# A change to a kernel

A Trainium2 kernel in raw Bass. Each change is traced through the code before it is run; then its result is given, and at the end why.

## The inputs

From the reference program:

~~~python
kernel_name = 'mk_decoder_preln_d1_seqx_r4_0e5453'
~~~

The reference program's inputs, by name, type and shape:

~~~text
x: float32 [8, 512, 256]
ctx_1024: float32 [8, 512, 256]
L0_attn_W_A: float32 [16, 256]
L0_attn_W_V: float32 [256, 256]
L0_attn_W_O: float32 [256, 256]
L0_attn_b_O: float32 [256]
L0_xattn_WK: float32 [256, 256]
L0_xattn_WV: float32 [256, 256]
L0_xattn_WQ: float32 [256, 256]
L0_ffn_router_w: float32 [256, 16]
L0_ffn_wg_r: float32 [16, 256, 64]
L0_ffn_wu_r: float32 [16, 256, 64]
L0_ffn_wd_r: float32 [16, 64, 256]
L0_ffn_wg_s: float32 [2, 256, 128]
L0_ffn_wu_s: float32 [2, 256, 128]
L0_ffn_wd_s: float32 [2, 128, 256]
~~~

## The kernel

This version passes the check below. Parts that the changes do not touch are left out, as marked.

~~~python
from contextlib import ExitStack
import concourse.bass as bass
from concourse import mybir
P = 128
ALU = mybir.AluOpType
ACT = mybir.ActivationFunctionType
AX = mybir.AxisListType
F32 = mybir.dt.float32
F16 = mybir.dt.float16
BF16 = mybir.dt.bfloat16
U32 = mybir.dt.uint32
I32 = mybir.dt.int32
B, S, E = 8, 512, 256
H, D = 16, 16
NE, MR = 16, 64
C = S // P
K2 = E // P
NSH = 2
PAIRS = NE * MR // P
MID = NSH + PAIRS
# ... lines 21 to 24 left out
SLOTS = 3
X_H = 256.0
X_W = 64.0
# ... lines 28 to 30 left out
X_QK = 1024.0
X_Q = 256.0
X_VX = 16.0
# ... lines 34 to 42 stand in the diff
    def at(self, n, count):
        return n * self.per_round + (count + self.before)
# ... lines 45 to 50 left out
        self.ready, self.taken = Signal(ready, n, n), Signal(taken, n, n)
    def bank(self, use):
        return self.banks[self.order.index(use) % 2]
    def is_ready(self, it, use):
        return self.ready.at(it, self.order.index(use) + 1)
    def was_ready(self, it, use):
        return self.ready.at(it, self.order.index(use) + 1 - len(self.order))
    def is_taken(self, it, use):
        return self.taken.at(it, self.order.index(use) + 1)
    def is_free(self, it, use):
        return self.taken.at(it, self.order.index(use) - 1)
    def reach(self, eng, signal, it, use=None):
        key = (id(eng), signal is self.ready)
        at = self.reached.get(key, 0)
# ... lines 65 to 72 left out
    def take(self, dve, it, use):
        self.reach(dve, self.taken, it, use)
# ... lines 75 to 77 left out
def three_passes(pe, out, stationary, moving, start, stop, **kw):
    pe.matmul(out, stationary[0], moving[0], start=start, stop=False, **kw)
    pe.matmul(out, stationary[0], moving[1], start=False, stop=False, **kw)
    return pe.matmul(out, stationary[1], moving[0], start=False, stop=stop, **kw)
def decoder_layer(nc, x, ctxT, wa, wv, wo, bo, wq, wk, wvx, rw, gu_s, wd_s, gu_r, wd_r, out):
    with ExitStack() as ctx:
        def sb(name, shape, dt=F32):
            return ctx.enter_context(nc.sbuf_tensor(name, shape, dt))
        def bank(name, shape=(P, 512), dt=F32):
            return ctx.enter_context(nc.psum_tensor(name, list(shape), dt))
        def sem(name):
            return ctx.enter_context(nc.semaphore(name))
        def sig(name, per_batch, before=0):
            return Signal(sem(name), per_batch, before)
# ... lines 92 to 99 stand in the diff
        w_gu = sb("w_gu", [P, 2, K2, 2 * MID * P], F16)
        w_d = sb("w_d", [P, 2, MID, E], F16)
# ... lines 102 to 109 left out
        b_o = sb("b_o", [P, E])
# ... lines 111 to 123 left out
        cT_in = sb("cT_in", [P, K2, S])
        cT = sb("cT", [P, 2, K2, S], F16)
        mix = sb("mix", [P, C, E])
        mixT = sb("mixT", [P, 2, K2, S], F16)
        vx = sb("vx", [P, 2, C, E], F16)
        qT = sb("qT", [P, 2, K2, S], F16)
        x_res = sb("x_res", [P, C, E])
        h2 = sb("h2", [P, C, E])
        h2T = sb("h2T", [P, 2, K2, S], F16)
# ... lines 133 to 138 left out
        probT = sb("probT", [P, 2, 2, S], F16)
        h3 = sb("h3", [P, C, E])
        x_out = sb("x_out", [P, C, E])
        h3T = sb("h3T", [P, 2, K2, S], F16)
        logit = sb("logit", [P, C, NE])
# ... lines 144 to 160 left out
        mid = sb("mid", [P, 2, SLOTS, S], F16)
# ... lines 162 to 165 left out
        loads = [
            ("wa", wa, w_a, K2, H),
            ("wv", wv, w_v, K2, E),
            ("wq", wq, w_q, K2, E),
            ("wk", wk, w_k, K2, E),
            ("wvx", wvx, w_vx, K2, E),
# ... lines 172 to 179 left out
        EARLY, MIDDLE = names.index("wk") + 1, names.index("rw")
        borrowed = {"gu_s": (x_out, 0), "wd_s": (h3, 0), "wo": (h3, 2), "wvx": (x_res, 0)}
        stage = sb("stage", [P, sum(k * n for name, _, _, k, n in loads if name not in borrowed)])
        staged, at = {}, 0
        for name, _, _, k, n in loads:
# ... lines 185 to 187 left out
            else:
                flat = stage[:, at:at + k * n]
# ... lines 190 to 200 stand in the diff
        w_lo = sem("w_lo")
        qk_product = sem("qk_product")
        qk_hi = sem("qk_hi")
        qk_lo = sem("qk_lo")
        const_made = sem("const_made")
        pads_stored = sem("pads_stored")
# ... lines 207 to 213 stand in the diff
        stats_done = [sig(f"stats_done{n}", 1) for n in range(3)]
        aggr_done = [sig(f"aggr_done{n}", 1) for n in range(3)]
        eps_added = [sig(f"eps_added{n}", 1) for n in range(3)]
        rstd_done = [sig(f"rstd_done{n}", 1) for n in range(3)]
# ... lines 218 to 224 stand in the diff
        mixT_hi = sig("mixT_hi", 2)
        z_maxed = sig("z_maxed", 2)
        z_exped = sig("z_exped", 1)
# ... lines 228 to 239 stand in the diff
        prob_scaled = sig("prob_scaled", C)
# ... lines 241 to 256 left out
        y_taken = sig("y_taken", 1, 2)
        def hold(eng, signal, value):
            eng.wait_ge(signal.sem, value)
            eng.sem_inc(held[eng.engine], 1)
        def backwards(row):
            return row.rearrange("p (c t) -> p c t", t=P)[:, :, ::-1]
        def parts(t, *index):
            return [t[(slice(None), a, *index)] for a in range(2)]
        def iterations(eng, iteration, start=1):
# ... lines 266 to 269 left out
            with eng.Fori(2, B - 1) as it:
                iteration(it, True, True, True, True)
# ... lines 272 to 277 stand in the diff
            def load_x(b):
# ... lines 279 to 298 stand in the diff
                    sp.dma_start(z_dram[it, :, PAD:ZROW].rearrange("(a h) s -> h a s", a=2),
                                 z_parts[:]).then_inc(z_stored.sem, 16)
                if d:
                    sp.wait_ge(turned.taken.sem, turned.is_taken(it, "combT"))
                    sp.dma_start(comb_dram, combT[:]).then_inc(comb_stored.sem, 16)
                    sp.wait_ge(comb_stored.sem, comb_stored.at(it - 2, 16))
                    for at in range(0, PAIRS, PAIRS // 2):
                        for g in range(2):
                            rows_of = bass.AP(comb_dram.tensor, comb_dram.offset + (2 * at + g) * S,
# ... lines 308 to 313 stand in the diff
                        sp.wait_ge(pads_stored, 16)
                    if m:
                        sp.wait_ge(mix_ready.sem, mix_ready.at(it - 1, 2))
                    for a in range(2):
# ... lines 318 to 327 stand in the diff
            iteration(0, True, False, False, True)
            iteration(1, True, True, False, True)
            sp.wait_ge(w_lo, len(loads))
# ... lines 331 to 333 left out
        def _(pool):
# ... lines 335 to 344 left out
            pool.tensor_copy(expert_no[:], expert_no_i[:]).then_inc(const_made, 1)
# ... lines 346 to 352 stand in the diff
                hold(pool, aggr_done[n], aggr_done[n].at(b, 1))
                pool.tensor_scalar(var_eps[n][:], mean_var[n][:, :, 1], EPS, X_H ** -2, ALU.add,
                                   ALU.mult).then_inc(eps_added[n].sem, 1)
                pool.wait_ge(eps_added[n].sem, eps_added[n].at(b, 1))
                pool.tensor_tensor(rstd[n][:], var_eps[n][:], minus_half[:], ALU.pow).then_inc(rstd_done[n].sem, 1)
            def part_mid(b, j):
                pool.wait_ge(mid_hi.sem, mid_hi.at(b, j + 1))
                pool.tensor_tensor(mid[:, 1, j % SLOTS], gated[:, j % SLOTS], mid[:, 0, j % SLOTS],
                                   ALU.subtract).then_inc(mid_split.sem, 1)
            def add_bias(b):
                pool.wait_ge(bo_loaded, 16)
# ... lines 364 to 375 stand in the diff
                    hold(pool, score.taken, score.is_taken(it, "z"))
                    pool.tensor_scalar(z_norm[:], z_exp[:], z_rsum[:], X_Z, ALU.mult, ALU.mult)\
# ... lines 378 to 388 left out
                if f and m:
                    pool.wait_ge(rows.taken.sem, rows.is_taken(it, "o2"))
                    add_bias(it)
# ... lines 392 to 402 stand in the diff
        @block.scalar
        def _(act):
            act.sem_inc(mix_taken.sem, 2)
            act.sem_inc(y_stored.sem, 16)
            def part_weights(some):
                for n in some:
                    name, _, dst, _, _ = loads[n]
# ... lines 410 to 416 left out
            def part_turned(it, b, dst, hi, use, scale=1.0, reverse=False):
                for k in range(K2):
                    act.wait_ge(turned.ready.sem, turned.is_ready(it, f"{use}.{k}"))
                    src = turned.bank(f"{use}.{k}")[:]
                    act.activation(dst[:, 0, k], backwards(src) if reverse else src, ACT.Copy,
                                   scale=scale).then_inc(hi.sem, 1)
            def take_mix(b, g):
                act.wait_ge(mix_ready.sem, mix_ready.at(b, g + 1))
                act.activation(mix[:, :, P * g:P * g + P].rearrange("p c (h d) -> p h c d", d=D),
                               wide[:, g].rearrange("p (h c d) -> p h c d", c=C, d=D),
                               ACT.Copy, scale=X_MIX / (X_Z * X_V)).then_inc(mix_taken.sem, 1)
            def part_values(it, b, c):
# ... lines 429 to 443 stand in the diff
                act.activation(prob[:, c % 2, 0:n], score.bank(f"s{c}")[:, 0:n], ACT.Exp, bias=s_bias[:, c:c + 1],
                               scale=1 / (X_Q * X_H), accum_out=s_sum[:, c:c + 1]).then_inc(prob_ready.sem, 1)
            def part_prob(it, b, c):
                act.wait_ge(turned.ready.sem, turned.is_ready(it, f"pt{c}"))
                n = P * (c + 1)
                act.activation(probT[:, 0, c % 2, 0:n], turned.bank(f"pt{c}")[:, 0:n], ACT.Copy,
                               scale=X_P).then_inc(probT_hi.sem, 1)
            def tanh(it, b, j):
                act.wait_ge(mid_split.sem, mid_split.at(b, j + 1 - SLOTS))
                act.wait_ge(score.ready.sem, score.is_ready(it, f"g{j}"))
                act.activation(gated[:, j % SLOTS], score.bank(f"g{j}")[:], ACT.Tanh,
                               scale=0.5 / (X_H * X_W)).then_inc(tanh_done.sem, 1)
            def part_mid(b, j):
# ... lines 457 to 466 stand in the diff
                    act.wait_ge(shifted.sem, shifted.at(it - 2, 2))
                    act.activation(e2[:], e2_in[:], ACT.Exp).then_inc(l_exped.sem, 1)
                    act.activation(l_exp[:], l_shift[:], ACT.Exp).then_inc(l_exped.sem, 1)
                if m:
# ... lines 471 to 506 stand in the diff
                    part_mid(it - 2, MID - 1)
                if n:
                    part_turned(it, it + 1, h1T, h1T_hi, "h1", reverse=True)
            part_weights(range(EARLY))
# ... lines 511 to 516 stand in the diff
        @block.vector
        def _(dve):
            turned.begin(dve, turned.taken, "h1.0")
            for banks in (score, rows):
# ... lines 521 to 527 stand in the diff
                    name, _, dst, _, _ = loads[n]
                    dve.wait_ge(w_hi, n + 1)
                    dve.scalar_tensor_tensor(dst[:, 1], staged[name], X_W, dst[:, 0], ALU.mult,
                                             ALU.subtract).then_inc(w_lo, 1)
# ... lines 532 to 536 left out
            def statistics(n, src, blocks):
                for c in blocks:
                    last = dve.bn_stats(stats[n][:, c], src[:, c])
                return last
# ... lines 541 to 554 left out
            def part_turned(it, b, dst, hi, use, reverse=False):
                for k in range(K2):
                    turned.take(dve, it, f"{use}.{k}")
                    dve.wait_ge(hi.sem, hi.at(b, k + 1))
                    src = turned.bank(f"{use}.{k}")[:]
                    dve.tensor_tensor(dst[:, 1, k], backwards(src) if reverse else src, dst[:, 0, k],
                                      ALU.subtract).then_inc(turned.taken.sem, 1)
            def part_values(it, b, c):
                rows.take(dve, it, f"v{c}")
                dve.wait_ge(val_hi.sem, val_hi.at(b, c // 2 + 1))
# ... lines 565 to 576 stand in the diff
                dve.reduce_max(s_nmax[:, c:c + 1], score.bank(f"s{c}")[:, 0:P * (c + 1)], AX.X,
# ... lines 578 to 581 left out
            def score_sum(it, b, c):
                dve.wait_ge(prob_ready.sem, prob_ready.at(b, c + 1))
                dve.tensor_scalar(s_scaled[:, c:c + 1], s_sum[:, c:c + 1], X_P * X_VX, None,
                                  ALU.mult).then_inc(prob_scaled.sem, 1)
                dve.wait_ge(prob_scaled.sem, prob_scaled.at(b, c + 1))
                dve.reciprocal(s_rsum[:, c:c + 1], s_scaled[:, c:c + 1]).then_inc(score.taken.sem, 1)
            def part_prob(it, b, c):
                turned.take(dve, it, f"pt{c}")
                dve.wait_ge(probT_hi.sem, probT_hi.at(b, c + 1))
                n = P * (c + 1)
                dve.scalar_tensor_tensor(probT[:, 1, c % 2, 0:n], turned.bank(f"pt{c}")[:, 0:n], X_P,
                                         probT[:, 0, c % 2, 0:n], ALU.mult, ALU.subtract).then_inc(turned.taken.sem, 1)
            def attended(it, c):
                rows.take(dve, it, f"p{c}")
                dve.wait_ge(score.taken.sem, score.is_taken(it, f"s{c}"))
                dve.wait_ge(rows.ready.sem, rows.is_ready(it, f"p{c}"))
                dve.scalar_tensor_tensor(x_res[:, c], rows.bank(f"p{c}")[:, 0:E], s_rsum[:, c:c + 1], x_res[:, c],
                                         ALU.mult, ALU.add).then_inc(rows.taken.sem, 1)
# ... lines 600 to 619 left out
                dve.wait_ge(rows.ready.sem, rows.is_ready(it, "logit"))
                dve.tensor_scalar(logit[:], rows.bank("logit")[:, 0:C * NE].rearrange("p (c e) -> p c e", c=C),
                                  1 / (X_H * X_W), None, ALU.mult).then_inc(rows.taken.sem, 1)
# ... lines 623 to 654 left out
            def take_comb(it):
                turned.take(dve, it, "combT")
                dve.wait_ge(turned.ready.sem, turned.is_ready(it, "combT"))
                dve.tensor_copy(combT[:], turned.bank("combT")[0:NE, :]).then_inc(turned.taken.sem, 1)
            def x_statistics(b):
# ... lines 660 to 665 stand in the diff
                    dve.reduce_max(z_nmax[:], score.bank("z")[0:H, :], AX.X, negate=True).then_inc(z_maxed.sem, 1)
                    dve.wait_ge(z_maxed.sem, z_maxed.at(it, 1))
                    dve.tensor_scalar(z_bias[:], z_nmax[:], D ** -0.5 / (X_H * X_W), None,
                                      ALU.mult).then_inc(z_maxed.sem, 1)
                if d:
                    route(it, it - 2)
                    if not m:
                        score.take(dve, it, "g0")
                        rows.take(dve, it, "u0")
# ... lines 675 to 680 stand in the diff
                    part_values(it, it, 0)
                if m:
# ... lines 683 to 690 stand in the diff
                        rows.take(dve, it, f"o{c}")
                        dve.wait_ge(rows.ready.sem, rows.is_ready(it, f"o{c}"))
                        dve.scalar_tensor_tensor(x_res[:, c:c + 2],
                                                 rows.bank(f"o{c}")[:].rearrange("p (c e) -> p c e", c=2),
                                                 1 / (X_MIX * X_W), x_bo[:, c:c + 2], ALU.mult,
                                                 ALU.add).then_inc(rows.taken.sem, 1)
# ... lines 697 to 747 stand in the diff
                if n:
# ... lines 749 to 771 left out
        def _(pe):
# ... lines 773 to 779 stand in the diff
                    turned.fill(pe, it, f"{use}.{k}")
# ... lines 781 to 784 left out
            def project(it, use, src, w):
                rows.fill(pe, it, use)
                for c in range(2):
                    at = P * (int(use[-1]) + c)
                    for k in range(K2):
# ... lines 790 to 795 stand in the diff
                    pe.wait_ge(rows.taken.sem, rows.is_taken(it - 1, "v2"))
                    pe.wait_ge(y_taken.sem, y_taken.at(b, -1))
# ... lines 798 to 814 left out
            def turn_probs(it, b, c):
                turned.fill(pe, it, f"pt{c}")
                pe.wait_ge(prob_ready.sem, prob_ready.at(b, c + 1))
                for t in range(c + 1):
                    last = pe.transpose(turned.bank(f"pt{c}")[:, P * t:P * t + P], prob[:, c % 2, P * t:P * t + P],
                                        ident[:])
                last.then_inc(turned.ready.sem, 1)
            def attend(it, c):
                rows.fill(pe, it, f"p{c}")
                pe.wait_ge(turned.taken.sem, turned.is_taken(it, f"pt{c}"))
                for t in range(c + 1):
                    last = three_passes(pe, rows.bank(f"p{c}")[:, 0:E], parts(probT, c % 2, slice(P * t, P * t + P)),
                                        parts(vx, t, slice(None)), start=(t == 0), stop=(t == c))
                last.then_inc(rows.ready.sem, 1)
# ... lines 829 to 836 left out
            def turn_comb(it):
                turned.fill(pe, it, "combT")
                pe.wait_ge(weighed.sem, weighed.at(it - 2, 8))
                for c in range(C):
                    last = pe.transpose(turned.bank("combT")[0:NE, P * c:P * c + P], comb[:, c], ident[:])
                last.then_inc(turned.ready.sem, 1)
            def down(b, j):
                pe.wait_ge(mid_split.sem, mid_split.at(b, j + 1))
                for c in range(C):
                    last = three_passes(pe, wide[:, c // 2, E * (c % 2):E * (c % 2) + E],
                                        parts(mid, j % SLOTS, slice(P * c, P * c + P)), parts(w_d, j, slice(None)),
                                        start=(j == 0 and c % 2 == 0), stop=(j == MID - 1), skip_group_check=True)
# ... lines 849 to 854 stand in the diff
# ... lines 855 to 860 left out
                if f:
                    score.fill(pe, it, "z")
                    pe.wait_ge(turned.taken.sem, turned.is_taken(it - 1, "h1.1"))
                    for k in range(K2):
# ... lines 865 to 871 stand in the diff
                    project(it, "v0", h1T, w_v)
                if m:
                    pe.wait_ge(mix_taken.sem, mix_taken.at(it - 1, 2))
# ... lines 875 to 927 stand in the diff
# ... lines 928 to 930 left out
                if n:
                    pe.wait_ge(h_ready[0].sem, h_ready[0].at(it + 1, 1))
# ... lines 933 to 938 stand in the diff
            turn(-1, "h1", h1)
            turned.reach(pe, turned.ready, -1)
            pe.wait_ge(w_lo, EARLY)
            for n in range(K2):
                for k in range(K2):
# ... lines 944 to 952 stand in the diff
# ... lines 953 to 989 left out
~~~

## The check

Each version is built for the chip and then run in the instruction-level simulator with its race detector on. The run must end, and the outputs must be finite and agree with the reference within bounds. A version can fail by a data race, a semaphore race, a deadlock, NaN or inf, wrong values, a read of memory that it has not written, or a refusal by the build. The simulator fills memory that was never written with NaN and refuses most reads of bytes that still belong to an earlier tile.

## Change 1, to the kernel above

~~~diff
--- before.py
+++ after.py
@@ -34,9 +34,13 @@
 X_P = 4096.0
 X_MID = 16.0
 TURNED = ["mix.0", "mix.1", "combT", "h2.0", "h2.1", "pt0", "pt1", "pt2", "pt3", "h3.0", "h3.1", "h1.0", "h1.1", "none"]
-SCORE = ["z", "g0", "g1", "s0", "s1", "g2", "s2", "g3", "s3", "g4", "g5", "g6", "g7", "g8", "g9", "none"]
-ROWS = (["logit", "v0", "v2", "x0", "o0", "o2", "x2", "u0", "u1", "u2", "u3", "p0", "u4", "p1", "u5", "p2"]
-        + ["u6", "p3", "u7", "u8", "u9", "none"])
+SCORE = ["z", "g0", "g1", "g2", "s0", "s1", "g3", "s2", "g4", "s3", "g5", "g6", "g7", "g8", "g9", "none"]
+ROWS = (["logit", "v0", "v2", "u0", "o0", "o2", "u1", "u2", "u3", "u4", "p0", "u5", "p1", "u6", "p2", "u7"]
+        + ["p3", "u8", "u9", "none"])
+AHEAD = 3
+CONTEXT_AT = {3: ((4, (0, 1)),), 4: ((4, (2, 3)),), 5: ((5, (0, 1)),), 6: ((5, (2, 3)),),
+              7: ((6, (0, 1, 2, 3)),), 8: ((7, (0, 1, 2, 3)),)}
+UNITS = 4
 class Signal:
     def __init__(self, sem, per_round, before=0):
         self.sem, self.per_round, self.before = sem, per_round, before
@@ -92,8 +96,8 @@
         w_a = sb("w_a", [P, 2, K2, H], F16)
         w_v = sb("w_v", [P, 2, K2, E], F16)
         w_o = sb("w_o", [P, 2, K2, E], F16)
-        w_q = sb("w_q", [P, 2, K2, E], F16)
-        w_k = sb("w_k", [P, 2, K2, E], F16)
+        w_q_k = sb("w_q_k", [P, 2, 2, K2, E], F16)
+        w_q, w_k = w_q_k[:, 0], w_q_k[:, 1]
         w_qk = sb("w_qk", [P, 2, K2, E], F16)
         w_vx = sb("w_vx", [P, 2, K2, E], F16)
         w_r = sb("w_r", [P, 2, K2, NE], F16)
@@ -190,11 +194,23 @@
                 at += k * n
             staged[name] = flat.rearrange("p (k n) -> p k n", k=k)
         comb_rows = stage[:, 0:PAIRS * S].rearrange("p (q s) -> p q s", q=PAIRS)
+        cT_ins = [cT_in[:], mid[:].rearrange("p a j s -> p (a j s)").bitcast(F32)[:, 0:K2 * S]
+                  .rearrange("p (k s) -> p k s", k=K2)]
+        cTs = [cT[:], w_q_k[:].rearrange("p w a k e -> p (w a k e)").rearrange("p (a k s) -> p a k s", a=2, k=K2)]
+        pairs = [(qT[:], vx[:]), (mixT[:], probT[:].rearrange("p a n (k e) -> p a (n k) e", e=E)),
+                 (h2T[:], h3T[:].rearrange("p a k (n e) -> p a (k n) e", e=E))]
+        for n in range(3):
+            q_v = [stage[:, 1024 * (2 * n + i):1024 * (2 * n + i + 1)].bitcast(F16) for i in range(2)]
+            pairs.append((q_v[0].rearrange("p (a k s) -> p a k s", a=2, k=K2),
+                          q_v[1].rearrange("p (a c e) -> p a c e", a=2, c=C)))
+        pairs += [pairs[3], pairs[4]]
         turned = Banks(TURNED, [bank(f"turned{k}") for k in range(2)], sem("turned_ready"), sem("turned_taken"))
         score = Banks(SCORE, [bank(f"score{k}") for k in range(2)], sem("score_ready"), sem("score_taken"))
         rows = Banks(ROWS, [bank(f"rows{k}") for k in range(2)], sem("rows_ready"), sem("rows_taken"))
         wide = bank("wide", [P, 2, 512])
         comb_dram = nc.dram_tensor("comb_scratch", [NE, S], F32, kind="Internal").ap()
+        q_dram = nc.dram_tensor("q_scratch", [B, P, 2 * K2 * S], F16, kind="Internal").ap()
+        v_dram = nc.dram_tensor("v_scratch", [B, P, 2 * C * E], F16, kind="Internal").ap()
         z_dram = nc.dram_tensor("z_scratch", [B, 2 * H, ZROW], F16, kind="Internal").ap()
         w_loaded = [sem(f"loaded_{n}") for n, *_ in loads]
         w_hi = sem("w_hi")
@@ -207,7 +223,9 @@
         bo_loaded = sem("bo_loaded")
         held = {eng.engine: sem(f"held_{n}") for n, eng in (("dve", nc.vector), ("pool", nc.gpsimd))}
         x_loaded = sig("x_loaded", 16)
-        c_loaded = sig("c_loaded", 16)
+        c_loaded = [sem(f"c_loaded{n}") for n in range(2)]
+        ctx_stored = [sem(f"ctx_stored{n}") for n in range(B)]
+        ctx_loaded = sig("ctx_loaded", 32)
         z_stored = sig("z_stored", 16)
         toep_loaded = sig("toep_loaded", 32)
         y_stored = sig("y_stored", 16, 16)
@@ -218,7 +236,10 @@
         h_ready = [sig(f"h_ready{n}", 1, 1) for n in range(3)]
         x_biased = sig("x_biased", 1, 1)
         c_hi = sig("c_hi", K2)
-        c_split = sig("c_split", K2, K2)
+        c_split = sig("c_split", K2)
+        ctx_ready = sig("ctx_ready", UNITS)
+        ctx_hi = sig("ctx_hi", UNITS)
+        ctx_taken = sig("ctx_taken", UNITS)
         h1T_hi = sig("h1T_hi", 2)
         h2T_hi = sig("h2T_hi", 2)
         h3T_hi = sig("h3T_hi", 2)
@@ -228,12 +249,8 @@
         z_scaled = sig("z_scaled", 2)
         z_split = sig("z_split", 1)
         val_hi = sig("val_hi", C // 2)
-        vx_hi = sig("vx_hi", C // 2)
         mix_ready = sig("mix_ready", 2)
         mix_taken = sig("mix_taken", 2, 2)
-        q_ready = sig("q_ready", 2, 2)
-        q_hi = sig("q_hi", 2)
-        q_split = sig("q_split", 2, 2)
         row_max = sig("row_max", C)
         score_maxed = sig("score_maxed", C)
         prob_ready = sig("prob_ready", C)
@@ -272,6 +289,10 @@
             iteration(B - 1, True, True, True, False)
             iteration(B, False, True, True, False)
             iteration(B + 1, False, False, True, False)
+        def context_unit(n, u, half):
+            if u < K2:
+                return pairs[n][0][:, half, u], X_Q / X_QK
+            return (pairs[n][1][:, half, 2 * (u - K2):2 * (u - K2) + 2].rearrange("p c e -> p (c e)"), X_VX / X_W)
         block = ctx.enter_context(nc.Block())
         @block.sync
         def _(sp):
@@ -279,20 +300,31 @@
                 sp.wait_ge(h_ready[0].sem, h_ready[0].at(b, 0))
                 sp.wait_ge(x_biased.sem, x_biased.at(b, 0))
                 sp.dma_start(x_in[:], x[b].rearrange("(c p) e -> p c e", p=P)).then_inc(x_loaded.sem, 16)
-            def load_context(b):
-                sp.wait_ge(c_split.sem, c_split.at(b, 0))
-                sp.dma_start(cT_in[:], ctxT[b].rearrange("(k p) s -> p k s", p=P)).then_inc(c_loaded.sem, 16)
+            def load_context(n):
+                if n >= 2:
+                    sp.wait_ge(c_split.sem, c_split.at(n - 2, K2))
+                sp.dma_start(cT_ins[n % 2], ctxT[n].rearrange("(k p) s -> p k s", p=P)).then_inc(c_loaded[n % 2], 16)
+            def store_context(n):
+                sp.wait_ge(ctx_taken.sem, ctx_taken.at(n, UNITS))
+                for dram, buf, inner in ((q_dram, pairs[n][0], "p a k s -> p (a k s)"),
+                                         (v_dram, pairs[n][1], "p a c e -> p (a c e)")):
+                    sp.dma_start(dram[n], buf.rearrange(inner)).then_inc(ctx_stored[n], 16)
+            def fetch_context(it, b):
+                sp.wait_ge(rows.ready.sem, rows.is_ready(it, "p3"))
+                sp.dma_start(qT[:].rearrange("p a k s -> p (a k s)"), q_dram[b]).then_inc(ctx_loaded.sem, 16)
+                sp.dma_start(vx[:].rearrange("p a c e -> p (a c e)"), v_dram[b]).then_inc(ctx_loaded.sem, 16)
             load_x(0)
             for n, (name, src, _, _, _) in enumerate(loads):
-                if n == MIDDLE:
+                sp.dma_start(staged[name], src.rearrange("(k p) n -> p k n", p=P)).then_inc(w_loaded[n], 16)
+                if name == "wk":
+                    load_context(0)
+                    sp.dma_start(b_o[:], bo.partition_broadcast(P)).then_inc(bo_loaded, 16)
+                if name == "wo":
                     sp.wait_ge(const_made, 1)
                     sp.dma_start(z_dram.rearrange("b r s -> (b r) s")[:, 0:PAD].rearrange("(n p) s -> p n s", p=P),
                                  zeros16[:]).then_inc(pads_stored, 16)
-                    load_x(1)
-                sp.dma_start(staged[name], src.rearrange("(k p) n -> p k n", p=P)).then_inc(w_loaded[n], 16)
-                if name == "wk":
-                    sp.dma_start(b_o[:], bo.partition_broadcast(P)).then_inc(bo_loaded, 16)
-                    load_context(0)
+            load_context(1)
+            load_x(1)
             def iteration(it, f, m, d, n):
                 if f:
                     sp.wait_ge(z_split.sem, z_split.at(it, 1))
@@ -308,6 +340,8 @@
                                               [[0, MR], [2 * S, PAIRS // 2], [1, S]])
                             sp.dma_start(comb_rows[MR * g:MR * g + MR, at:at + PAIRS // 2], rows_of)\
                                 .then_inc(comb_loaded[2 * at // PAIRS].sem, 16)
+                if f and m and not d:
+                    store_context(2)
                 if f:
                     sp.wait_ge(z_stored.sem, z_stored.at(it, 16))
                     if not m:
@@ -318,10 +352,21 @@
                         src = z_dram[it, a * H:(a + 1) * H, PAD - P + 1:ZROW]
                         skewed = bass.AP(src.tensor, src.offset, [[1, P], [ZROW, H], [1, S]])
                         sp.dma_start(toep[:, a], skewed).then_inc(toep_loaded.sem, 16)
-                if n:
-                    if m:
-                        load_x(it + 1)
-                    load_context(it + 1)
+                if f and not m:
+                    load_context(2)
+                    load_context(3)
+                    store_context(1)
+                if n and m:
+                    load_x(it + 1)
+                if f and m and not d:
+                    for k in range(4, B):
+                        load_context(k)
+                        store_context(k - 1)
+                    store_context(B - 1)
+                    for k in range(1, B):
+                        sp.wait_ge(ctx_stored[k], 32)
+                if f and m:
+                    fetch_context(it, it)
                 if d:
                     sp.wait_ge(y_taken.sem, y_taken.at(it - 2, 1))
                     sp.dma_start(out[it - 2].rearrange("(c p) e -> p c e", p=P), x_out[:]).then_inc(y_stored.sem, 16)
@@ -346,7 +391,6 @@
             pool.wait_ge(const_made, 8)
             pool.tensor_copy(ident16[:], ident[:]).then_inc(const_made, 1)
             pool.sem_inc(x_biased.sem, 1)
-            pool.sem_inc(c_split.sem, K2)
             pool.sem_inc(x_kept.sem, 1)
             pool.sem_inc(mid_split.sem, MID)
             def reciprocal_deviation(b, n):
@@ -364,12 +408,17 @@
                 for c in range(C):
                     last = pool.tensor_tensor(x_bo[:, c], x_in[:, c], b_o[:], ALU.add)
                 last.then_inc(x_biased.sem, 1)
-            def part_context_columns(b, k):
-                pool.wait_ge(c_hi.sem, c_hi.at(b, k + 1))
-                pool.tensor_tensor(cT[:, 1, k], cT_in[:, k], cT[:, 0, k], ALU.subtract).then_inc(c_split.sem, 1)
+            def part_context_columns(n):
+                for k in range(K2):
+                    pool.wait_ge(c_hi.sem, c_hi.at(n, k + 1))
+                    pool.tensor_tensor(cTs[n % 2][:, 1, k], cT_ins[n % 2][:, k], cTs[n % 2][:, 0, k],
+                                       ALU.subtract).then_inc(c_split.sem, 1)
             def iteration(it, f, m, d, n):
+                first = f and m and not d
                 if f and not m:
                     add_bias(it)
+                if first:
+                    part_context_columns(2)
                 if f:
                     if m:
                         pool.wait_ge(z_stored.sem, z_stored.at(it, 0))
@@ -392,11 +441,13 @@
                 for j in range(MID):
                     if d:
                         part_mid(it - 2, j)
-                    if f and j in (2, 3):
-                        part_context_columns(it, j - 2)
-                    if n and j == (4 if d else 1):
+                    if f and not m and j in (0, 2):
+                        part_context_columns(j // 2)
+                    if first and j in (0, 2, 4, 7, 9):
+                        part_context_columns({0: 3, 2: 4, 4: 5, 7: 6, 9: 7}[j])
+                    if n and j == (4 if d else 5 if m else 1):
                         reciprocal_deviation(it + 1, 0)
-                    if m and j == 5:
+                    if m and j == (8 if first else 5):
                         reciprocal_deviation(it - 1, 2)
             reciprocal_deviation(0, 0)
             iterations(pool, iteration, 0)
@@ -429,15 +480,19 @@
                 act.wait_ge(rows.ready.sem, rows.is_ready(it, f"v{c}"))
                 act.activation(val[:, 0, c:c + 2].rearrange("p c e -> p (c e)"), rows.bank(f"v{c}")[:], ACT.Copy,
                                scale=X_V / (X_H * X_W)).then_inc(val_hi.sem, 1)
-            def part_context(it, b, c):
-                act.wait_ge(rows.ready.sem, rows.is_ready(it, f"x{c}"))
-                act.activation(vx[:, 0, c:c + 2].rearrange("p c e -> p (c e)"), rows.bank(f"x{c}")[:], ACT.Copy,
-                               scale=X_VX / X_W).then_inc(vx_hi.sem, 1)
-            def part_context_columns(b):
-                act.wait_ge(c_loaded.sem, c_loaded.at(b, 16))
-                act.wait_ge(q_ready.sem, q_ready.at(b, 0))
+            def part_context_columns(n):
+                act.wait_ge(c_loaded[n % 2], 16 * (n // 2 + 1))
+                if n >= 2:
+                    act.wait_ge(ctx_ready.sem, ctx_ready.at(n - 2, UNITS))
                 for k in range(K2):
-                    act.activation(cT[:, 0, k], cT_in[:, k], ACT.Copy).then_inc(c_hi.sem, 1)
+                    act.activation(cTs[n % 2][:, 0, k], cT_ins[n % 2][:, k], ACT.Copy).then_inc(c_hi.sem, 1)
+            def part_context(n, units):
+                if n >= 6 and 0 in units:
+                    act.wait_ge(ctx_stored[n - 3], 32)
+                for u in units:
+                    act.wait_ge(ctx_ready.sem, ctx_ready.at(n, u + 1))
+                    dst, scale = context_unit(n, u, 0)
+                    act.activation(dst, wide[:, u % 2], ACT.Copy, scale=scale).then_inc(ctx_hi.sem, 1)
             def exp_scores(it, b, c):
                 act.wait_ge(score_maxed.sem, score_maxed.at(b, c + 1))
                 n = P * (c + 1)
@@ -457,10 +512,17 @@
                 act.wait_ge(gated_done.sem, gated_done.at(b, j + 1))
                 act.activation(mid[:, 0, j % SLOTS], gated[:, j % SLOTS], ACT.Copy).then_inc(mid_hi.sem, 1)
             def iteration(it, f, m, d, n):
+                first = f and m and not d
+                if first:
+                    part_context_columns(2)
+                    part_context(1, range(UNITS))
                 if f:
                     act.wait_ge(z_maxed.sem, z_maxed.at(it, 2))
                     act.activation(z_exp[:], backwards(score.bank("z")[0:H, :]), ACT.Exp, bias=z_bias[:],
                                    scale=D ** -0.5 / (X_H * X_W), accum_out=z_sum[:]).then_inc(z_exped.sem, 1)
+                if first:
+                    part_context_columns(3)
+                    part_context(2, range(UNITS))
                 if m:
                     take_mix(it - 1, 0)
                 if d:
@@ -471,36 +533,42 @@
                     take_mix(it - 1, 1)
                 if f:
                     part_values(it, it, 0)
+                if first:
+                    act.wait_ge(ctx_stored[1], 32)
                 if m:
                     part_turned(it, it - 1, mixT, mixT_hi, "mix")
                 if f:
                     part_values(it, it, 2)
-                if m:
-                    part_context(it, it - 1, 0)
-                    part_context(it, it - 1, 2)
-                    for k in range(K2):
-                        act.wait_ge(q_ready.sem, q_ready.at(it - 1, k + 1))
-                        act.activation(qT[:, 0, k], wide[:, k], ACT.Copy, scale=X_Q / X_QK).then_inc(q_hi.sem, 1)
-                if d:
-                    tanh(it, it - 2, 0)
+                if f and not m:
+                    part_context_columns(1)
+                    part_context(0, range(UNITS))
+                for j in range(AHEAD):
+                    if d:
+                        tanh(it, it - 2, j)
+                        if j:
+                            part_mid(it - 2, j - 1)
+                if first:
+                    act.wait_ge(w_lo, len(loads))
+                    part_context(3, range(UNITS))
+                    part_context_columns(4)
+                    act.wait_ge(ctx_stored[2], 32)
                 if m:
                     part_turned(it, it - 1, h2T, h2T_hi, "h2")
-                if d:
-                    tanh(it, it - 2, 1)
-                    part_mid(it - 2, 0)
-                if m:
                     exp_scores(it, it - 1, 0)
                     exp_scores(it, it - 1, 1)
-                for j in range(2, MID):
+                for j in range(AHEAD, MID):
                     if d:
                         tanh(it, it - 2, j)
                         part_mid(it - 2, j - 1)
-                    if m and j < C + 2:
-                        part_prob(it, it - 1, j - 2)
-                        if j < C:
-                            exp_scores(it, it - 1, j)
-                    if f and j == 3:
-                        part_context_columns(it)
+                    if m and j < C + AHEAD:
+                        part_prob(it, it - 1, j - AHEAD)
+                        if j - 1 < C:
+                            exp_scores(it, it - 1, j - 1)
+                    if first and j in CONTEXT_AT:
+                        for k, units in CONTEXT_AT[j]:
+                            part_context(k, units)
+                            if units[-1] == UNITS - 1 and k + 2 < B:
+                                part_context_columns(k + 2)
                 if m:
                     part_turned(it, it - 1, h3T, h3T_hi, "h3")
                 if d:
@@ -511,6 +579,7 @@
             part_turned(-1, 0, h1T, h1T_hi, "h1", reverse=True)
             part_product()
             part_weights(range(EARLY, MIDDLE))
+            part_context_columns(0)
             iteration(0, True, False, False, True)
             part_weights(range(MIDDLE, len(loads)))
             iterations(act, iteration)
@@ -521,7 +590,6 @@
                 dve.sem_inc(banks.taken.sem, len(banks.order))
             for n in range(3):
                 dve.sem_inc(h_ready[n].sem, 1)
-            dve.sem_inc(q_split.sem, 2)
             dve.sem_inc(y_taken.sem, 2)
             def part_weights(some):
                 for n in some:
@@ -565,12 +633,13 @@
                 dve.scalar_tensor_tensor(val[:, 1, c:c + 2].rearrange("p c e -> p (c e)"), rows.bank(f"v{c}")[:],
                                          X_V / (X_H * X_W), val[:, 0, c:c + 2].rearrange("p c e -> p (c e)"),
                                          ALU.mult, ALU.subtract).then_inc(rows.taken.sem, 1)
-            def part_context(it, b, c):
-                rows.take(dve, it, f"x{c}")
-                dve.wait_ge(vx_hi.sem, vx_hi.at(b, c // 2 + 1))
-                dve.scalar_tensor_tensor(vx[:, 1, c:c + 2].rearrange("p c e -> p (c e)"), rows.bank(f"x{c}")[:],
-                                         X_VX / X_W, vx[:, 0, c:c + 2].rearrange("p c e -> p (c e)"),
-                                         ALU.mult, ALU.subtract).then_inc(rows.taken.sem, 1)
+            def part_context(n, units):
+                for u in units:
+                    dve.wait_ge(ctx_hi.sem, ctx_hi.at(n, u + 1))
+                    hi, scale = context_unit(n, u, 0)
+                    lo, _ = context_unit(n, u, 1)
+                    dve.scalar_tensor_tensor(lo, wide[:, u % 2], scale, hi, ALU.mult,
+                                             ALU.subtract).then_inc(ctx_taken.sem, 1)
             def score_max(it, b, c):
                 score.take(dve, it, f"s{c}")
                 dve.wait_ge(score.ready.sem, score.is_ready(it, f"s{c}"))
@@ -660,6 +729,9 @@
                 dve.wait_ge(x_loaded.sem, x_loaded.at(b, 16))
                 aggregate(b, 0, statistics(0, x_in, range(C)))
             def iteration(it, f, m, d, n):
+                first = f and m and not d
+                if first:
+                    part_context(1, range(UNITS))
                 if f:
                     score.take(dve, it, "z")
                     dve.wait_ge(score.ready.sem, score.is_ready(it, "z"))
@@ -675,6 +747,8 @@
                 if f:
                     dve.wait_ge(z_exped.sem, z_exped.at(it, 1))
                     dve.reciprocal(z_rsum[:], z_sum[:]).then_inc(score.taken.sem, 1)
+                if first:
+                    part_context(2, range(UNITS))
                 if d:
                     weigh(it - 2)
                 if f:
@@ -683,8 +757,13 @@
                     part_turned(it, it - 1, mixT, mixT_hi, "mix")
                 if f:
                     part_values(it, it, 2)
-                if m:
-                    part_context(it, it - 1, 0)
+                if f and not m:
+                    part_context(0, range(UNITS))
+                if d and m:
+                    take_comb(it)
+                if d:
+                    gate(it, it - 2, 0)
+                if m:
                     dve.wait_ge(x_biased.sem, x_biased.at(it - 1, 1))
                     dve.wait_ge(x_kept.sem, x_kept.at(it - 2, 1))
                     for c in range(0, C, 2):
@@ -697,51 +776,52 @@
                         hold(dve, rows.taken, rows.is_taken(it, f"o{c}"))
                         last = statistics(1, x_res, range(c, c + 2))
                     aggregate(it - 1, 1, last)
-                    part_context(it, it - 1, 2)
-                    if d:
-                        take_comb(it)
-                    for k in range(K2):
-                        dve.wait_ge(q_hi.sem, q_hi.at(it - 1, k + 1))
-                        dve.scalar_tensor_tensor(qT[:, 1, k], wide[:, k], X_Q / X_QK, qT[:, 0, k], ALU.mult,
-                                                 ALU.subtract).then_inc(q_split.sem, 1)
+                if d and not m:
+                    take_comb(it)
+                if d:
+                    gate(it, it - 2, 1)
+                if first:
+                    part_context(3, (0, 1))
+                if m:
                     normalise(it - 1, it, 1, x_res, h2)
-                if d:
-                    gate(it, it - 2, 0)
-                    if not m:
-                        take_comb(it)
+                if first:
+                    part_context(3, (2, 3))
+                if d:
+                    gate(it, it - 2, 2)
                 if m:
                     part_turned(it, it - 1, h2T, h2T_hi, "h2")
-                if d:
-                    gate(it, it - 2, 1)
-                if m:
                     for c in range(2):
                         score_max(it, it - 1, c)
                         score_sum(it, it - 1, c)
-                for j in range(2, MID):
+                for j in range(AHEAD, MID):
                     if d:
                         gate(it, it - 2, j)
                     if m:
-                        if not d and j - 2 < C:
-                            part_prob(it, it - 1, j - 2)
-                        if 0 <= j - 3 < C:
-                            attended(it, j - 3)
-                        if 0 <= j - 4 < C - 1:
-                            hold(dve, rows.taken, rows.is_taken(it, f"p{j - 4}"))
-                            statistics(2, x_res, [j - 4])
-                        if d and j - 2 < C:
-                            part_prob(it, it - 1, j - 2)
-                        if j < C:
-                            score_max(it, it - 1, j)
-                            score_sum(it, it - 1, j)
-                        if j == 6:
+                        at = j - AHEAD
+                        if not d and at < C:
+                            part_prob(it, it - 1, at)
+                        if 0 <= at - 1 < C:
+                            attended(it, at - 1)
+                        if 0 <= at - 2 < C - 1:
+                            hold(dve, rows.taken, rows.is_taken(it, f"p{at - 2}"))
+                            statistics(2, x_res, [at - 2])
+                        if d and at < C:
+                            part_prob(it, it - 1, at)
+                        if j - 1 < C:
+                            score_max(it, it - 1, j - 1)
+                            score_sum(it, it - 1, j - 1)
+                        if at == C:
                             hold(dve, rows.taken, rows.is_taken(it, "p3"))
                             aggregate(it - 1, 2, statistics(2, x_res, [C - 1]))
-                        if j == 7:
+                        if at == C + 1:
                             normalise(it - 1, it, 2, x_res, h3)
+                    if first and j in CONTEXT_AT:
+                        for k, units in CONTEXT_AT[j]:
+                            part_context(k, units)
                     if n:
                         if j == 5:
                             x_statistics(it + 1)
-                        if j == 8:
+                        if j == MID - 1:
                             normalise(it + 1, it, 0, x_in, h1)
                 if m:
                     part_turned(it, it - 1, h3T, h3T_hi, "h3")
@@ -773,7 +853,6 @@
             turned.begin(pe, turned.ready, "h1.0")
             for banks in (score, rows):
                 pe.sem_inc(banks.ready.sem, len(banks.order))
-            pe.sem_inc(q_ready.sem, 2)
             pe.wait_ge(const_made, 9)
             def turn(it, use, src):
                 for k in range(K2):
@@ -790,6 +869,26 @@
                         last = three_passes(pe, rows.bank(use)[:, E * c:E * c + E], parts(src, k, slice(at, at + P)),
                                             parts(w, k, slice(None)), start=(k == 0), stop=(k == K2 - 1))
                 last.then_inc(rows.ready.sem, 1)
+            def context(n, units):
+                if 0 in units:
+                    pe.wait_ge(c_split.sem, c_split.at(n, K2))
+                for u in units:
+                    if ctx_taken.at(n, u - 1) > 0:
+                        pe.wait_ge(ctx_taken.sem, ctx_taken.at(n, u - 1))
+                    for c in range(2):
+                        for k in range(K2):
+                            if u < K2:
+                                if c:
+                                    continue
+                                last = three_passes(pe, wide[:, u], parts(w_qk, k, slice(P * u, P * u + P)),
+                                                    parts(cTs[n % 2], k, slice(None)), start=(k == 0),
+                                                    stop=(k == K2 - 1))
+                            else:
+                                at = P * (2 * (u - K2) + c)
+                                last = three_passes(pe, wide[:, u % 2, E * c:E * c + E],
+                                                    parts(cTs[n % 2], k, slice(at, at + P)),
+                                                    parts(w_vx, k, slice(None)), start=(k == 0), stop=(k == K2 - 1))
+                    last.then_inc(ctx_ready.sem, 1)
             def toeplitz(it, b, g):
                 if g == 0:
                     pe.wait_ge(toep_loaded.sem, toep_loaded.at(b, 32))
@@ -849,6 +948,7 @@
                 if j == MID - 1:
                     last.then_inc(y_ready.sem, 1)
             def iteration(it, f, m, d, n):
+                first = f and m and not d
                 if d:
                     rows.fill(pe, it, "logit")
                     pe.wait_ge(turned.taken.sem, turned.is_taken(it - 1, "h3.1"))
@@ -865,7 +965,10 @@
                         last = three_passes(pe, score.bank("z")[0:H, :], parts(w_a, k, slice(None)),
                                             parts(h1T, k, slice(None)), start=(k == 0), stop=(k == K2 - 1))
                     last.then_inc(score.ready.sem, 1)
-                if m:
+                if first:
+                    context(2, range(UNITS))
+                if m:
+                    pe.wait_ge(ctx_taken.sem, ctx_taken.at(2 if first else B - 1, UNITS))
                     toeplitz(it, it - 1, 0)
                     toeplitz(it, it - 1, 1)
                 if f:
@@ -875,53 +978,60 @@
                     turn(it, "mix", mix)
                 if f:
                     project(it, "v2", h1T, w_v)
-                if m:
-                    pe.wait_ge(c_split.sem, c_split.at(it - 1, K2))
-                    project(it, "x0", cT, w_vx)
+                if f and not m:
+                    context(0, range(UNITS))
+                if d and m:
+                    turn_comb(it)
+                if d:
+                    gate_up(it, 0)
+                if m:
                     pe.wait_ge(turned.taken.sem, turned.is_taken(it, "mix.1"))
                     project(it, "o0", mixT, w_o)
                     project(it, "o2", mixT, w_o)
-                    project(it, "x2", cT, w_vx)
-                    if d:
-                        turn_comb(it)
-                    for h in range(K2):
-                        for k in range(K2):
-                            last = three_passes(pe, wide[:, h], parts(w_qk, k, slice(P * h, P * h + P)),
-                                                parts(cT, k, slice(None)), start=(k == 0), stop=(k == K2 - 1))
-                        last.then_inc(q_ready.sem, 1)
-                if d:
-                    gate_up(it, 0)
-                    if not m:
-                        turn_comb(it)
+                if d and not m:
+                    turn_comb(it)
+                if d:
+                    gate_up(it, 1)
+                if d and m:
+                    down(it - 2, 0)
+                if d:
+                    gate_up(it, 2)
+                if d and not m:
+                    pe.wait_ge(y_taken.sem, y_taken.at(it - 2, 0))
+                    down(it - 2, 0)
+                if first:
+                    context(3, range(UNITS))
                 if m:
                     pe.wait_ge(h_ready[1].sem, h_ready[1].at(it - 1, 1))
                     turn(it, "h2", h2)
-                if d:
-                    gate_up(it, 1)
-                if m:
-                    pe.wait_ge(q_split.sem, q_split.at(it - 1, 2))
+                if d and m:
+                    down(it - 2, 1)
+                if m:
+                    pe.wait_ge(ctx_loaded.sem, ctx_loaded.at(it - 1, 0))
+                    if first:
+                        pe.wait_ge(ctx_taken.sem, ctx_taken.at(0, UNITS))
                     pe.wait_ge(turned.taken.sem, turned.is_taken(it, "h2.1"))
                     scores(it, 0)
                     scores(it, 1)
-                if d and m:
-                    down(it - 2, 0)
-                for j in range(2, MID):
+                for j in range(AHEAD, MID):
                     if d:
                         gate_up(it, j)
                     if m:
-                        if d and 0 <= j - 3 < C:
-                            attend(it, j - 3)
-                        if j - 2 < C:
-                            turn_probs(it, it - 1, j - 2)
-                        if j < C:
-                            scores(it, j)
-                        if not d and 0 <= j - 3 < C:
-                            attend(it, j - 3)
-                    if d and m and j < C:
+                        at = j - AHEAD
+                        if d and 0 <= at - 1 < C:
+                            attend(it, at - 1)
+                        if at < C:
+                            turn_probs(it, it - 1, at)
+                        if j - 1 < C:
+                            scores(it, j - 1)
+                        if not d and 0 <= at - 1 < C:
+                            attend(it, at - 1)
+                    if first and j in CONTEXT_AT:
+                        for k, units in CONTEXT_AT[j]:
+                            context(k, units)
+                    if d and m and j <= C:
                         down(it - 2, j - 1)
-                    if d and not m and j == 2:
-                        pe.wait_ge(y_taken.sem, y_taken.at(it - 2, 0))
-                    if d and (not m or j > C):
+                    if d and (not m or j > C + 1):
                         down(it - 2, j - 2)
                 if m:
                     pe.wait_ge(h_ready[2].sem, h_ready[2].at(it - 1, 1))
@@ -933,6 +1043,8 @@
                     turn(it, "h1", h1)
                 if d:
                     down(it - 2, MID - 1)
+                if f and not m:
+                    context(1, range(UNITS))
                 for banks in (turned, score, rows):
                     banks.reach(pe, banks.ready, it)
             pe.wait_ge(h_ready[0].sem, h_ready[0].at(0, 1))
@@ -944,9 +1056,9 @@
                     last = three_passes(pe, wide[:, n, 0:E], parts(w_q, k, slice(P * n, P * n + P)),
                                         parts(w_k, k, slice(None)), start=(k == 0), stop=(k == K2 - 1))
                 last.then_inc(qk_product, 1)
+            pe.wait_ge(w_lo, MIDDLE)
+            pe.wait_ge(qk_lo, 2)
             iteration(0, True, False, False, True)
-            pe.wait_ge(qk_lo, 2)
-            pe.wait_ge(w_lo, MIDDLE)
             iteration(1, True, True, False, True)
             pe.wait_ge(w_lo, len(loads))
             with pe.Fori(2, B - 1) as it:
~~~

### Trace

1. Hunks in diff order.
- SCORE, ROWS: reordered, x0/x2 removed; AHEAD=3, CONTEXT_AT, UNITS=4 added.
- w_q and w_k become halves of w_q_k.
- cT_ins: cT_in, and `mid` bitcast. cTs: cT, and w_q_k. `pairs`: qT/vx, mixT/probT, h2T/h3T, three slices of stage, two of them repeated.
- q_dram and v_dram added. c_loaded becomes two semaphores; ctx_stored is one per batch; ctx_ready/hi/taken count 4 per context; q_* and vx_hi go.
- SP: load_context, store_context, fetch_context, mostly in iteration 1 (`first`).
- Pool: part_context_columns(n) at chosen j.
- ACT: part_context_columns(n), part_context; tanh runs AHEAD.
- DVE: part_context; gate and score order.
- PE: context(n, units); gate_up and down order; earlier waits on w_lo and qk_lo.

2. Shapes. `mid` holds 2\*3\*512 fp16 = 1536 fp32 a partition; 1024 are used. w_q_k holds 2\*2\*2\*256 = 2048 fp16, as 2\*2\*512 needs. probT as (n k)=4 by 256 fits vx. Each stage slice is 1024 fp32 = 2048 fp16; the last ends at 6144. wv, wq and wk (1536) plus gu_r (4096) and wd_r (2048) already exceed that, taking the sizes w_gu and w_d imply. The shapes fit.

3. Bank orders. ROWS has 20 names and SCORE 16, both even, so parity survives the rounds. PE issues z, g0, g1, g2, s0, s1, then g3, s2, g4, s3: this is SCORE. Rows run u0, o0, o2, u1, u2, u3, u4, p0, u5, p1, ...: this is ROWS. o2 (index 5) needs u0 taken, and DVE runs gate 0 before the o loop. Closed.

4. mid slots: does gate_up(j) follow down(j-3)? With m: down 0 before g2, down 1 before g3, down 2 at j=3, down 3 at j=4, none at j=5, down 4 at j=6, down 7 at j=9. gate_up(6) follows down 3 and gate_up(9) follows down 6. The Trainium skill's TensorE page says matmuls complete in program order, so the ready increment covers the earlier read.

5. `wide`: unit u waits `ctx_taken.at(n, u - 1)`, that is 4n+u-1, so the unit two earlier is out of its bank. For n=0, u=0 and u=1 the test skips the wait; the qk product is covered by `pe.wait_ge(qk_lo, 2)`, now before iteration 0. Toeplitz in iteration 1 waits ctx_taken 12, and context(3) follows the mix_taken wait. In iteration 2 the wait is 32. Closed. DVE's prologue that yields w_lo MIDDLE is left out.

6. Buffer reuse through the pairs. mixT/probT: `act.wait_ge(ctx_stored[1], 32)` before mix is parted. h2T/h3T: `ctx_stored[2]` before h2. Stage: `act.wait_ge(w_lo, len(loads))` before part_context(3). For n=6 and 7 ACT waits ctx_stored[3] and [4]. comb_rows is written in iteration 2, after SP has waited on all of ctx_stored. fetch_context waits p3, which follows all scores on PE; scores wait ctx_loaded.at(it-1, 0) = 0, 32, ..., 224 against 32 per fetch. Closed.

7. Column splitting. Does each of contexts 0 to 7 get its ACT half? ACT calls part_context_columns(0) before iteration 0, (1) inside it, then in iteration 1 (2), (3), and (4) after part_context(3). In the loop: `if units[-1] == UNITS - 1 and k + 2 < B: part_context_columns(k + 2)`. j=3: k=4, units (0,1), no call. j=4: k=4, units (2,3): columns(6). j=5: no. j=6: k=5: columns(7). j=7: k=6, 8<8 false. j=8: no. Columns(5) is never called. Pool does call 5: `{0: 3, 2: 4, 4: 5, 7: 6, 9: 7}`.

8. Counts of c_hi (2 per call, no offset). After columns(4): 10. Can ACT's columns(6) proceed at j=4? It needs ctx_ready.at(4, 4)=20 (context 4 is complete on PE) and c_loaded[0] >= 64, the loads 0, 2, 4, 6. SP runs load 4, store 3, load 5 (c_split 8), store 4 (ctx_taken 20), load 6 (c_split 10). All are available, so columns(6) runs and c_hi becomes 12.

9. Pool at j=4 runs part_context_columns(5): it waits c_hi.at(5, 1)=11 and then 12. Those values come from columns(6). It then reads `cT_ins[1]`, the mid bytes that DMA load 5 writes, and cTs[1][:, 0], which still holds context 3's high half. Is load 5 ordered before this read? Its semaphore is c_loaded[1] at 48; only columns(5) would wait for that. columns(6) waits c_loaded[0]. Load 5 was issued before load 6 on SP, but the Trainium skill's DMA page says completion is not FIFO per issuing engine and that an earlier DMA's writes are ordered only by its own full semaphore count. No ctx_stored wait helps either: stores wait on ctx_taken. So DMA write and Pool read of mid are unordered on every schedule.

10. Onward. c_split reaches 12, so PE runs context(5) with context 3's high part and a mismatched residual. Load 7 into the same mid bytes is issued on c_split 12, again with no wait on load 5. columns(7) at j=6 waits c_loaded[1] >= 64, which arrives, and c_hi becomes 14. Pool's columns(6) at j=7 takes 13 and 14. Pool's columns(7) at j=9 waits c_hi 15, and no further increment exists in iteration 1: seven calls give 14. Later iterations do not call it either. Pool stops, c_split stays at 14, PE's context(7) at j=8 waits 16, and everything behind stands still.

11. Weighing. One missing call yields two faults. The hang at Pool j=9 and PE context(7) is certain if the run gets there. Earlier, at Pool j=4, the read of mid against load 5 has no ordering edge at all, and the race detector should meet it first while simulating. The forecast is a data race, with the deadlock the close alternative if the detector does not report that pair at once.

Verdict before the run: it fails with a data race (chance of passing: 2 in 100).

### Result

The version deadlocked.

~~~text
DeadlockException: Deadlock detected!
simulate(): machine quiescent with 19 timeline(s) still parked — deadlock:
  core 0 I-120: parked on SemWait { wait: SyncWait { sync_type: semaphore, id: 162, ant_name: Some("ctx_taken"), wait_mode: sem_ge_imm, wait_value: Some(32), wait_reg: None }, receive_overhead_ns: 0 }
  core 0 I-1505: parked on SemWait { wait: SyncWait { sync_type: semaphore, id: 161, ant_name: Some("ctx_hi"), wait_mode: sem_ge_imm, wait_value: Some(29), wait_reg: None }, receive_overhead_ns: 7 }
  core 0 I-3457: parked on SemWait { wait: SyncWait { sync_type: semaphore, id: 159, ant_name: Some("c_split"), wait_mode: sem_ge_imm, wait_value: Some(16), wait_reg: None }, receive_overhead_ns: 12 }
  core 0 I-354: parked on SemWait { wait: SyncWait { sync_type: semaphore, id: 158, ant_name: Some("c_hi"), wait_mode: sem_ge_imm, wait_value: Some(15), wait_reg: None }, receive_overhead_ns: 35 }
  core 0 I-735: parked on SemWait { wait: SyncWait { sync_type: semaphore, id: 160, ant_name: Some("ctx_ready"), wait_mode: sem_ge_imm, wait_value: Some(29), wait_reg: None }, receive_overhead_ns: 8 }
[cut]
~~~

## Trying a fix

Steps 7 and 10 of the trace name it: without `part_context_columns(5)`, Pool stays at c_hi 15, PE at c_split 16, ACT at ctx_ready 29, DVE at ctx_hi 29; ctx_taken 32 is SP's. The list is cut. ACT must split 5, 6, 7 in Pool's order, hence `k + 1`.

~~~diff
--- before.py
+++ after.py
@@ -568,6 +568,6 @@
                         for k, units in CONTEXT_AT[j]:
                             part_context(k, units)
-                            if units[-1] == UNITS - 1 and k + 2 < B:
-                                part_context_columns(k + 2)
+                            if units[-1] == UNITS - 1 and k + 1 < B:
+                                part_context_columns(k + 1)
                 if m:
                     part_turned(it, it - 1, h3T, h3T_hi, "h3")
~~~

ACT now splits 5, 6 and 7 at j=4, 6 and 7, before Pool's turns at 4, 7 and 9; c_hi ends at 16. Loads 5, 6 and 7 need ctx_taken 16, 20 and 24, all reachable by then, and each split waits for its own load. The likely remaining risk is a fault in iteration 2 or later, which the hang hid, or one in lines left out. Chance of passing: 86 in 100.

The patched version passed the check.

The run confirms that with `k + 1` the check ends without deadlock, race or wrong values; the patched version was not run on a chip. The patch cures the fault by supplying context 5's missing split. It takes back none of the change; columns(6) moves from j=4 to j=6 and columns(7) from j=6 to j=7. No further place needs mending in the printed lines.

## Why change 1 failed

The deciding rule is counting in the code: a cumulative semaphore names no context, so Pool's call 5 is served by whichever ACT call comes next, and the waits stop on a missing call only at the last one, where the total is short. The run bears this out.

Before the change, ACT and Pool each split one context per iteration at a fixed place, so their totals agreed by construction.

A chip would hang too. The Trainium skill's page on debugging hangs lists an unsatisfiable set of semaphore waits as a usual cause.

The trace in hindsight. Steps 7 and 10 found the missing call and the exact stop. Step 9 went wrong, and step 11 ranked its race first. Step 9 said that "DMA write and Pool read of mid are unordered on every schedule", assuming that a wait on load 6 says nothing about load 5.

The Trainium skill's DMA page limits that. Each semaphore increment lands only after every earlier write from that SDMA engine, across its queues. The page's example of the danger is a later DMA that uses fewer engines than the earlier one.

Both loads run `ctxT[n].rearrange("(k p) s -> p k s", p=P)` from the same queue, with 128 as the slowest dimension on both sides, so both take k = 16 by that page. ACT's columns(6) waits `c_loaded[0]` at 64, which needs all of load 6. Load 5 had then landed before Pool saw `c_hi` 11.

The message reports no race. The patched version does not depend on this order, because its columns(5) waits `c_loaded[1]` at 48.

To carry over. When hand-placed calls feed a cumulative semaphore, list the calls on the producer and on the consumer and compare their order and totals. Before calling an earlier DMA unordered behind a later one's full count, compare the engines that the two use.
